# A change to a kernel

A Trainium2 kernel in raw Bass. Each change is traced through the code before it is run; then its result is given, and at the end why.

## The inputs

From the reference program:

~~~python
kernel_name = 'mk_dlrm_tower_d1_rec_r8_d1bef4'
~~~

The reference program's inputs, by name, type and shape:

~~~text
dense_ctx: float32 [2048, 16]
ids: int32 [2048, 26]
tbl_0: float32 [1250, 32]
tbl_1: float32 [1250, 32]
tbl_2: float32 [125000, 32]
tbl_3: float32 [125000, 32]
tbl_4: float32 [1000, 32]
tbl_5: float32 [1250, 32]
tbl_6: float32 [1250, 32]
tbl_7: float32 [1000, 32]
tbl_8: float32 [1250, 32]
tbl_9: float32 [1000, 32]
tbl_10: float32 [1250, 32]
tbl_11: float32 [12500, 32]
tbl_12: float32 [1250, 32]
tbl_13: float32 [12500, 32]
tbl_14: float32 [1250, 32]
tbl_15: float32 [125000, 32]
tbl_16: float32 [1250, 32]
tbl_17: float32 [1250, 32]
tbl_18: float32 [1250, 32]
tbl_19: float32 [1000, 32]
tbl_20: float32 [125000, 32]
tbl_21: float32 [12500, 32]
tbl_22: float32 [125000, 32]
tbl_23: float32 [12500, 32]
tbl_24: float32 [1000, 32]
tbl_25: float32 [1250, 32]
W_top1: float32 [272, 512]
b_top1: float32 [512]
W_top2: float32 [512, 256]
b_top2: float32 [256]
W_top3: float32 [256, 1]
L0_rec_W1: float32 [128, 26, 26]
L0_rec_b1: float32 [128]
L0_rec_W2: float32 [128, 128, 26]
L0_rec_b2: float32 [128]
~~~

## The kernel

This version passes the check below.

~~~python
from contextlib import ExitStack
import concourse.bass as bass
from concourse import mybir
fp32 = mybir.dt.float32
int32 = mybir.dt.int32
ALU = mybir.AluOpType
ACT = mybir.ActivationFunctionType
NP = 128
B, F, K = 2048, 26, 32
H = 128
ND = 16
N1, N2 = 512, 256
TILES = B // NP
Q = NP // K
GROUPS = NP // Q
HALF = GROUPS // 2
UNIT = 4
UNITS = GROUPS // UNIT
BANK = 512
HF = F // 2
def tri(r):
    return r * (r + 1) // 2
NPAIR = tri(HF)
CONST = NPAIR
FIELD0 = 96
ROWS = FIELD0 + HF
ONE = F
TS = F + 1
PACK4 = [(0, 4), (4, 7)]
PACK2 = (7, 10)
PLAIN = (10, HF)
CROSS = [(0, 4), (4, 7), (7, 10), (10, 13)]
P4, P2, PX = 0, 4, 7
NPACK = PX + 4
V_ONE = 0
V_CROSS = 2
V_OTHER = V_CROSS + 4
V_PLAIN = V_OTHER + F
V_P4 = V_PLAIN + 2 * (HF - PLAIN[0])
V_P2 = V_P4 + 4
NV = V_P2 + 3
K4, K2, KX = 96 + tri(7), 64 + tri(10), 96 + HF
def build(nc, dense_ctx, ids, tables, W_top1, b_top1, W_top2, b_top2, W_top3, W1, b1, W2, b2, out):
    ctx = ExitStack()
    with ctx:
        def sb(name, shape, dt=fp32):
            return ctx.enter_context(nc.sbuf_tensor(name, shape, dt))
        def sem(name):
            return ctx.enter_context(nc.semaphore(name))
        idx = [sb(f"idx{n}", [NP, F], int32) for n in range(2)]
        emb = [sb(f"emb{n}", [NP, F * K]) for n in range(2)]
        embT = [sb(f"embT{n}", [NP, F * GROUPS]) for n in range(2)]
        diag = sb("diag", [NP, 2, GROUPS, Q, F + 1])
        PAIRS_SIZE, PACK_SIZE = 2 * HALF * 2 * ROWS, 2 * NPACK * NP
        work = sb("work", [NP, PAIRS_SIZE + PACK_SIZE])
        pairs = work[:, 0:PAIRS_SIZE].rearrange("p (n g c x) -> p n g c x", n=2, g=HALF, c=2)
        packs = work[:, PAIRS_SIZE:PAIRS_SIZE + PACK_SIZE].rearrange("p (n s b) -> p n s b", n=2, s=NPACK)
        t_area = sb("t_area", [NP, 2 * 2 * TS * NP])
        tsum = t_area[:, :].rearrange("p (n s b) -> p n s b", n=2, s=2 * TS)
        v = sb("v", [NP, NV, H])
        ident = sb("ident", [NP, NP])
        top1 = sb("top1", [NP, 2, N1])
        top1d = sb("top1d", [K, N1])
        top2 = sb("top2", [NP, N1 // NP, N2])
        top3 = sb("top3", [NP, N2 // NP])
        bias2 = sb("bias2", [NP, N2 // NP])
        b2k = sb("b2k", [NP, 1])
        denseT = sb("denseT", [K, B])
        z = sb("z", [NP, 2, NP])
        h1 = sb("h1", [NP, N1 // NP, NP])
        h2 = sb("h2", [NP, N2 // NP, NP])
        y = sb("y", [1, B])
        moved = work[:, 0:F * F * HF].rearrange("p (c x y z) -> p c x y z", c=2, x=HF, y=F)
        assert F * F * HF <= PAIRS_SIZE + PACK_SIZE
        cut = [0]
        def part_of_t_area(size):
            cut[0] += size
            assert cut[0] <= 2 * 2 * TS * NP
            return t_area[:, cut[0] - size:cut[0]]
        w2raw = part_of_t_area(H * F).rearrange("p (i m) -> p i m", m=F)
        w2T = part_of_t_area(F * H).rearrange("p (m h) -> p m h", h=H)
        extra = part_of_t_area(2 * F * NPAIR).rearrange("p (c y x) -> p c y x", c=2, y=F)
        w1raw = part_of_t_area(F * F).rearrange("p (r c) -> p r c", c=F)
        w1p = part_of_t_area(2 * (NPAIR + 1)).rearrange("p (c x) -> p c x", c=2)
        w1s = part_of_t_area(2 * F * HF).rearrange("p (c y z) -> p c y z", c=2, y=F)
        dense, dense_q = (v[:, s:s + TILES * K // H, :].rearrange("p s (t c) -> p (s t) c", c=K) for s in (0, 4))
        psum = ctx.enter_context(nc.psum_tensor("psum", [NP, 8, BANK], fp32))
        z_ps, h1_ps, h2_ps, y_ps = (psum[:, n, :] for n in range(4, 8))
        w1_in, w2_in, b1_in, b2_in = sem("w1_in"), sem("w2_in"), sem("b1_in"), sem("b2_in")
        dense_in, top_in = sem("dense_in"), sem("top_in")
        idx_in = [sem(f"idx_in{n}") for n in range(2)]
        gathered = [sem(f"gathered{n}") for n in range(2)]
        ident_zero, ident_ready = sem("ident_zero"), sem("ident_ready")
        dense_pad = sem("dense_pad")
        dve_own = sem("dve_own")
        sym_ready = sem("sym_ready")
        prep_full = sem("prep_full")
        prep_out = sem("prep_out")
        extra_ready = sem("extra_ready")
        consts_ready = sem("consts_ready")
        embT_ready, diag_ready = sem("embT_ready"), sem("diag_ready")
        pairs_ready = sem("pairs_ready")
        packs_ready = sem("packs_ready")
        t_full, t_out = sem("t_full"), sem("t_out")
        z_full, z_out = sem("z_full"), sem("z_out")
        h1_full, h1_out = sem("h1_full"), sem("h1_out")
        h2_full, h2_out = sem("h2_full"), sem("h2_out")
        y_full, y_out = sem("y_full"), sem("y_out")
        stored = sem("stored")
        ROWS_IN = 16 * F
        w2T_jobs = [range(m, min(m + 4, F)) for m in range(0, F, 4)]
        v_jobs = []
        for c in range(2):
            for nu in range(0, HF, 4):
                v_jobs.append([("other", c, a, V_OTHER + c * HF + a, CONST + 1, 0) for a in range(nu, min(nu + 4, HF))])
        for c in range(2):
            own = []
            for j, (lo, hi) in enumerate(PACK4):
                own += [("own", c, mu, V_P4 + mu - lo, tri(mu + 1), 32 * (2 * c + j)) for mu in range(lo, hi)]
            own += [("own", c, mu, V_P2 + mu - PACK2[0], tri(mu + 1), 64 * c) for mu in range(*PACK2)]
            own += [("own", c, mu, V_PLAIN + c * (HF - PLAIN[0]) + mu - PLAIN[0], tri(mu + 1), 0) for mu in range(*PLAIN)]
            v_jobs += [own[n:n + 4] for n in range(0, len(own), 4)]
        for j, (lo, hi) in enumerate(CROSS):
            v_jobs.append([("cross", 0, nu, V_CROSS + nu - lo, HF, 32 * j) for nu in range(lo, hi)])
        v_jobs.append([("one", c, 0, V_ONE + c, NPAIR + 1 - c, 0) for c in range(2)])
        AFTER_W2T = len(w2T_jobs)
        AFTER_MOVED = AFTER_W2T + F
        PREPS = AFTER_MOVED + len(v_jobs)
        def prep_bank(n):
            return psum[:, 4 + n % 4, :]
        block = ctx.enter_context(nc.Block())
        @block.sync
        def _(eng):
            def load_idx(t, n):
                eng.dma_start(idx[n][:, :], ids[bass.ts(t, NP), :]).then_inc(idx_in[n], 16)
            load_idx(0, 0)
            load_idx(1, 1)
            eng.dma_start(w2raw.rearrange("p i m -> p (i m)"), W2.rearrange("h i m -> h (i m)")).then_inc(w2_in, 16)
            eng.dma_start(w1raw.rearrange("p r c -> p (r c)"), W1.rearrange("h r c -> h (r c)")).then_inc(w1_in, 16)
            for c in range(2):
                eng.dma_start(w1p[:, c, NPAIR:NPAIR + 1], b1.rearrange("(h o) -> h o", o=1)).then_inc(b1_in, 16)
            eng.dma_start(b2k[:, :], b2.rearrange("(h o) -> h o", o=1)).then_inc(b2_in, 16)
            eng.wait_ge(dense_pad, 1)
            eng.dma_start(dense[:, :, 0:ND], dense_ctx.rearrange("(t p) c -> p t c", p=NP)).then_inc(dense_in, 16)
            eng.dma_start(top1[:, :, :], W_top1[0:2 * H, :].rearrange("(a p) n -> p a n", p=NP)).then_inc(top_in, 16)
            eng.dma_start(top1d[0:ND, :], W_top1[2 * H:2 * H + ND, :]).then_inc(top_in, 16)
            eng.dma_start(top1d[ND:ND + 1, :], b_top1.rearrange("(o n) -> o n", o=1)).then_inc(top_in, 16)
            eng.dma_start(top2[:, :, :], W_top2.rearrange("(a p) n -> p a n", p=NP)).then_inc(top_in, 16)
            eng.dma_start(top3[:, :], W_top3.rearrange("(p a) o -> p (a o)", p=NP)).then_inc(top_in, 16)
            eng.dma_start(bias2[:, :], b_top2.rearrange("(p a) -> p a", p=NP)).then_inc(top_in, 16)
            with eng.Fori(1, TILES // 2) as i:
                for n in range(2):
                    eng.wait_ge(gathered[n], ROWS_IN * i)
                    load_idx(2 * i + n, n)
            eng.wait_ge(y_out, TILES)
            eng.dma_start(out.rearrange("b o -> o b"), y[:, :]).then_inc(stored, 16)
            eng.wait_ge(stored, 16)
        LOADS_TOP = 6
        @block.gpsimd
        def _(eng):
            eng.memset(ident[:, :], 0.0).then_inc(ident_zero, 1)
            eng.wait_ge(ident_zero, 1)
            eng.affine_select(out=ident[:, :], in_=ident[:, :], compare_op=ALU.not_equal, fill=1.0, base=0,
                              pattern=[[-1, NP]], channel_multiplier=1).then_inc(ident_ready, 1)
            def gather(i, n):
                eng.wait_ge(idx_in[n], 16 * i + 16)
                eng.nop(nofuse=True)
                for f in range(F):
                    eng.indirect_dma_start(
                        emb[n][:, f * K:(f + 1) * K], None, tables[f],
                        bass.IndirectOffsetOnAxis(ap=idx[n][:, f:f + 1], axis=0),
                    ).then_inc(gathered[n], 16)
            gather(0, 0)
            gather(0, 1)
            with eng.Fori(1, TILES // 2) as i:
                for n in range(2):
                    eng.wait_ge(embT_ready, 2 * i + n - 1)
                    gather(i, n)
        @block.vector
        def _(eng):
            own = 0
            nc.vector.memset(dense, 1.0).then_inc(dense_pad, 1)
            nc.vector.memset(extra, 0.0)
            nc.vector.memset(diag[:, :, :, :, :], 0.0).then_inc(dve_own, 1)
            own += 1
            eng.wait_ge(dve_own, own)
            for q in range(Q):
                part = slice(K * q, K * q + K)
                nc.vector.memset(diag[part, :, :, q, ONE], 1.0)
            eng.wait_ge(w1_in, 16)
            diagonal = w1raw.rearrange("p r c -> p (r c)")[:, 0:F * F:F + 1]
            nc.vector.tensor_scalar(diagonal, diagonal, 0.5, None, ALU.mult).then_inc(dve_own, 1)
            own += 1
            eng.wait_ge(dve_own, own)
            w1t = w1raw.rearrange("p r c -> p c r")
            for c in range(2):
                mine = slice(HF * c, HF * c + HF)
                for o in range(2):
                    rows = slice(HF * (c ^ o), HF * (c ^ o) + HF)
                    nc.vector.tensor_tensor(w1s[:, c, HF * o:HF * o + HF, :], w1raw[:, rows, mine],
                                            w1t[:, rows, mine], ALU.add)
                for r in range(HF):
                    rows, cols = HF * c + r, slice(HF * c, HF * c + r + 1)
                    last = nc.vector.tensor_tensor(w1p[:, c, tri(r):tri(r) + r + 1], w1raw[:, rows, cols],
                                                   w1t[:, rows, cols], ALU.add)
            last.then_inc(sym_ready, 1)
            eng.wait_ge(dense_in, 16)
            nc.vector.transpose(dense_q.rearrange("p t c -> p (t c)"), dense.rearrange("p t c -> p (t c)"))\
                .then_inc(dve_own, 1)
            own += 1
            eng.wait_ge(dve_own, own)
            for q in range(Q):
                dst = denseT[0:ND + 1, :].rearrange("p (t q g) -> p q t g", q=Q, g=GROUPS)[:, q]
                last = nc.vector.tensor_copy(dst, dense_q[K * q:K * q + ND + 1, :, :])
            last.then_inc(dve_own, 1)
            own += 1
            eng.wait_ge(dve_own, own)
            nc.vector.memset(v[:, :, :], 0.0)
            eng.wait_ge(b2_in, 16)
            nc.vector.tensor_scalar(b2k[:, :], b2k[:, :], float(K), None, ALU.mult).then_inc(consts_ready, 1)
            eng.wait_ge(prep_out, AFTER_MOVED)
            for c in range(2):
                m = moved[:, c]
                halves = bass.AP(m.tensor, m.offset, [list(m.ap[0]), [F * HF + 1, HF], [HF, F]])
                last = nc.vector.tensor_scalar(halves, halves, 0.5, None, ALU.mult)
            last.then_inc(dve_own, 1)
            own += 1
            eng.wait_ge(dve_own, own)
            for c in range(2):
                by_x = moved[:, c].rearrange("p x y z -> p y z x")
                for r in range(HF):
                    at = tri(r)
                    last = nc.vector.tensor_tensor(extra[:, c, r + 1:F, at:at + r + 1], moved[:, c, r, r + 1:F, 0:r + 1],
                                                   by_x[:, r + 1:F, r, 0:r + 1], ALU.add)
                    if r:
                        last = nc.vector.tensor_copy(extra[:, c, r, at:at + r], by_x[:, r, r, 0:r])
            last.then_inc(extra_ready, 1)
            eng.wait_ge(extra_ready, 1)
            nc.vector.memset(pairs[:, :, :, 0, CONST:FIELD0], 1.0)
            nc.vector.memset(pairs[:, :, :, 1, CONST:ROWS], 1.0)
            nc.vector.memset(packs, 0.0).then_inc(dve_own, 1)
            own += 1
            eng.wait_ge(dve_own, own)
            def tile(t, i, n):
                eng.wait_ge(gathered[n], ROWS_IN * i + ROWS_IN)
                if not (isinstance(t, int) and t < 2):
                    eng.wait_ge(diag_ready, t - 1)
                nc.vector.transpose(embT[n][:, :], emb[n][:, :]).then_inc(embT_ready, 1)
                eng.wait_ge(embT_ready, t + 1)
                e = embT[n][:, :].rearrange("p (m g) -> p g m", g=GROUPS)
                for half in range(2):
                    if not (isinstance(t, int) and t < 1):
                        eng.wait_ge(t_full, UNITS * t - UNITS + (UNITS // 2) * (half + 1))
                    g = slice(HALF * half, HALF * half + HALF)
                    for c in range(2):
                        for r in range(HF):
                            f = HF * c + r
                            nc.vector.tensor_tensor(pairs[:, half, :, c, tri(r):tri(r) + r + 1], e[:, g, HF * c:f + 1],
                                                    e[:, g, f:f + 1].broadcast_to([NP, HALF, r + 1]), ALU.mult)
                    nc.vector.tensor_copy(pairs[:, half, :, 0, FIELD0:ROWS], e[:, g, 0:HF]).then_inc(pairs_ready, 1)
                if not (isinstance(t, int) and t < 2):
                    eng.wait_ge(z_full, t - 1)
                eng.wait_ge(t_out, UNITS * t + UNITS)
                for c in range(2):
                    s = c * TS + c * HF
                    for j, (lo, hi) in enumerate(PACK4):
                        at = 32 * (2 * c + j)
                        nc.vector.tensor_copy(packs[at:at + tri(hi), n, P4:P4 + hi - lo, :],
                                              tsum[0:tri(hi), n, s + lo:s + hi, :])
                    lo, hi = PACK2
                    nc.vector.tensor_copy(packs[64 * c:64 * c + tri(hi), n, P2:P2 + hi - lo, :],
                                          tsum[0:tri(hi), n, s + lo:s + hi, :])
                for j, (lo, hi) in enumerate(CROSS):
                    last = nc.vector.tensor_copy(packs[32 * j:32 * j + HF, n, PX:PX + hi - lo, :],
                                                 tsum[FIELD0:ROWS, n, HF + lo:HF + hi, :])
                last.then_inc(packs_ready, 1)
            tile(0, 0, 0)
            tile(1, 0, 1)
            with eng.Fori(1, TILES // 2) as i:
                for n in range(2):
                    tile(2 * i + n, i, n)
        @block.scalar
        def _(eng):
            for n, ms in enumerate(w2T_jobs):
                eng.wait_ge(prep_full, n + 1)
                nc.scalar.copy(w2T[:, ms[0]:ms[-1] + 1, :].rearrange("p m h -> p (m h)"),
                               prep_bank(n)[:, 0:len(ms) * H]).then_inc(prep_out, 1)
            for x in range(F):
                n = AFTER_W2T + x
                eng.wait_ge(prep_full, n + 1)
                nc.scalar.copy(moved[:, x // HF, x % HF].rearrange("p y z -> p (y z)"), prep_bank(n)[:, 0:F * HF])\
                    .then_inc(prep_out, 1)
            eng.wait_ge(consts_ready, 1)
            for n, job in enumerate(v_jobs, AFTER_MOVED):
                eng.wait_ge(prep_full, n + 1)
                if job[0][0] == "own" or job[0][0] == "one":
                    for a, (_, _, _, s, rows, at) in enumerate(job):
                        last = nc.scalar.copy(v[at:at + rows, s, :], prep_bank(n)[0:rows, a * H:(a + 1) * H])
                else:
                    _, _, _, s, rows, at = job[0]
                    last = nc.scalar.copy(v[at:at + rows, s:s + len(job), :].rearrange("p s h -> p (s h)"),
                                          prep_bank(n)[0:rows, 0:len(job) * H])
                last.then_inc(prep_out, 1)
            def fill_diag(t, n):
                eng.wait_ge(embT_ready, t + 1)
                if not (isinstance(t, int) and t < 2):
                    eng.wait_ge(t_full, UNITS * t - UNITS)
                for q in range(Q):
                    part = slice(K * q, K * q + K)
                    last = nc.scalar.copy(diag[part, n, :, q, 0:F],
                                          embT[n][part, :].rearrange("p (m g) -> p g m", g=GROUPS))
                last.then_inc(diag_ready, 1)
            def unit_out(t, n, u):
                if u == 0 and not (isinstance(t, int) and t < 2):
                    eng.wait_ge(z_full, t - 1)
                    eng.wait_ge(packs_ready, t - 1)
                eng.wait_ge(t_full, UNITS * t + u + 1)
                src = psum[0:ROWS, 2 * (u % 2):2 * (u % 2) + 2, :].rearrange("p a (b c) -> p (a b) c", b=2)
                src = src[:, :, 0:Q * 2 * TS].rearrange("p g (q s) -> p g q s", q=Q)
                dst = tsum[0:ROWS, n].rearrange("p s (q g) -> p g q s", q=Q)[:, UNIT * u:UNIT * u + UNIT]
                nc.scalar.copy(dst, src).then_inc(t_out, 1)
            def z_move(t):
                if not (isinstance(t, int) and t < 1):
                    eng.wait_ge(h1_full, t)
                eng.wait_ge(z_full, t + 1)
                nc.scalar.copy(z[:, 0, :], z_ps[:, 0:NP])
                nc.scalar.activation(z[:, 1, :], z_ps[:, NP:2 * NP], ACT.Identity, bias=b2k[:, 0:1]).then_inc(z_out, 1)
            def h1_move(t):
                if not (isinstance(t, int) and t < 1):
                    eng.wait_ge(h2_full, t)
                eng.wait_ge(h1_full, t + 1)
                nc.scalar.activation(h1[:, :, :].rearrange("p a b -> p (a b)"), h1_ps, ACT.Relu).then_inc(h1_out, 1)
            def h2_move(t):
                if not (isinstance(t, int) and t < 1):
                    eng.wait_ge(y_full, t)
                eng.wait_ge(h2_full, t + 1)
                for a in range(N2 // NP):
                    last = nc.scalar.activation(h2[:, a, :], h2_ps[:, a * NP:(a + 1) * NP], ACT.Relu,
                                                bias=bias2[:, a:a + 1])
                last.then_inc(h2_out, 1)
            def y_move(t):
                eng.wait_ge(y_full, t + 1)
                nc.scalar.copy(y[0:1, bass.ts(t, NP)], y_ps[0:1, 0:NP]).then_inc(y_out, 1)
            def step(t, n):
                known = isinstance(t, int)
                if not known or t < TILES:
                    for u in range(UNITS // 2):
                        unit_out(t, n, u)
                if not known or t >= 2:
                    h1_move(t - 2)
                if not known or t < TILES:
                    for u in range(UNITS // 2, UNITS):
                        unit_out(t, n, u)
                if not known or t >= 2:
                    h2_move(t - 2)
                if not known or t + 1 < TILES:
                    fill_diag(t + 1, 1 - n)
                if not known or 1 <= t <= TILES:
                    z_move(t - 1)
                if not known or t >= 2:
                    y_move(t - 2)
            eng.wait_ge(top_in, 16 * LOADS_TOP)
            fill_diag(0, 0)
            for t in range(4):
                step(t, t % 2)
            with eng.Fori(2, TILES // 2 - 1) as i:
                for n in range(2):
                    step(2 * i + n, n)
            for t in range(TILES - 2, TILES + 2):
                step(t, t % 2)
        @block.tensor
        def _(eng):
            def free_bank(n):
                if n >= 4:
                    eng.wait_ge(prep_out, n - 3)
            eng.wait_ge(ident_ready, 1)
            eng.wait_ge(w2_in, 16)
            for n, ms in enumerate(w2T_jobs):
                free_bank(n)
                for a, m in enumerate(ms):
                    last = nc.tensor.transpose(prep_bank(n)[:, a * H:(a + 1) * H], w2raw[:, :, m], ident[:, :])
                last.then_inc(prep_full, 1)
            eng.wait_ge(sym_ready, 1)
            for x in range(F):
                n = AFTER_W2T + x
                eng.wait_ge(prep_out, max(n - 3, x // 4 + 1))
                nc.tensor.matmul(prep_bank(n)[:, 0:F * HF], w2T[:, x, :],
                                 w1s[:, x // HF].rearrange("p y z -> p (y z)"),
                                 start=True, stop=True).then_inc(prep_full, 1)
            eng.wait_ge(b1_in, 32)
            eng.wait_ge(extra_ready, 1)
            for n, job in enumerate(v_jobs, AFTER_MOVED):
                free_bank(n)
                for a, (what, c, third, _, rows, _) in enumerate(job):
                    dst = prep_bank(n)[0:rows, a * H:(a + 1) * H]
                    if what == "one":
                        last = nc.tensor.matmul(dst, w1p[:, c, 0:rows], ident[:, :], start=True, stop=True)
                    elif what == "cross":
                        last = nc.tensor.matmul(dst, w1s[:, c, HF + third, 0:rows], ident[:, :], start=True, stop=True)
                    else:
                        y_local = third + HF * (what == "other")
                        m = HF * c + third if what == "own" else HF * (1 - c) + third
                        nc.tensor.matmul(dst, w1p[:, c, 0:rows], w2T[:, m, :], start=True, stop=False)
                        pr = min(rows, NPAIR)
                        last = nc.tensor.matmul(prep_bank(n)[0:pr, a * H:(a + 1) * H], extra[:, c, y_local, 0:pr],
                                                ident[:, :], start=False, stop=True)
                last.then_inc(prep_full, 1)
            def t_units(t, n, half):
                eng.wait_ge(pairs_ready, 2 * t + half + 1)
                if half == 0:
                    eng.wait_ge(diag_ready, t + 1)
                for u in range(half * UNITS // 2, (half + 1) * UNITS // 2):
                    if not (isinstance(t, int) and UNITS * t + u < 2):
                        eng.wait_ge(t_out, UNITS * t + u - 1)
                    for j in range(UNIT):
                        g = UNIT * u + j
                        at = (j % 2) * (BANK // 2)
                        dst = psum[0:ROWS, 2 * (u % 2) + j // 2, at:at + Q * 2 * TS]
                        dst = dst.rearrange("p (q s) -> p q s", q=Q)
                        for c in range(2):
                            last = nc.tensor.matmul(dst[:, :, c * TS:(c + 1) * TS], pairs[:, half, g % HALF, c, :],
                                                    diag[:, n, g, :, :], start=True, stop=True)
                    last.then_inc(t_full, 1)
            def cin(t, n):
                eng.wait_ge(packs_ready, t + 1)
                if isinstance(t, int) and t == 0:
                    eng.wait_ge(prep_out, PREPS)
                else:
                    eng.wait_ge(z_out, t)
                terms = [(V_ONE + c, tsum, c * TS + ONE, NPAIR + 1 - c) for c in range(2)]
                terms += [(V_CROSS + a, packs, PX + a, KX) for a in range(4)]
                for a, (s, src, slot, rows) in enumerate(terms):
                    nc.tensor.matmul(z_ps[:, 0:NP], v[0:rows, s, :], src[0:rows, n, slot, :],
                                     start=(a == 0), stop=(a == len(terms) - 1))
                terms = []
                for c in range(2):
                    terms += [(V_OTHER + c * HF + nu, tsum, c * TS + (1 - c) * HF + nu, CONST + 1) for nu in range(HF)]
                    terms += [(V_PLAIN + c * (HF - PLAIN[0]) + mu - PLAIN[0], tsum, c * TS + c * HF + mu, NPAIR)
                              for mu in range(*PLAIN)]
                terms += [(V_P4 + a, packs, P4 + a, K4) for a in range(4)]
                terms += [(V_P2 + a, packs, P2 + a, K2) for a in range(3)]
                for a, (s, src, slot, rows) in enumerate(terms):
                    last = nc.tensor.matmul(z_ps[:, NP:2 * NP], v[0:rows, s, :], src[0:rows, n, slot, :],
                                            start=(a == 0), stop=(a == len(terms) - 1))
                last.then_inc(z_full, 1)
            def layer1(t):
                eng.wait_ge(z_out, t + 1)
                if not (isinstance(t, int) and t < 1):
                    eng.wait_ge(h1_out, t)
                for a in range(N1 // NP):
                    dst = h1_ps[:, a * NP:(a + 1) * NP]
                    cols = slice(a * NP, (a + 1) * NP)
                    for s in range(2):
                        nc.tensor.matmul(dst, top1[:, s, cols], z[:, s, :], start=(s == 0), stop=False)
                    last = nc.tensor.matmul(dst, top1d[0:ND + 1, cols], denseT[0:ND + 1, bass.ts(t, NP)],
                                            start=False, stop=True)
                last.then_inc(h1_full, 1)
            def layer2(t):
                eng.wait_ge(h1_out, t + 1)
                if not (isinstance(t, int) and t < 1):
                    eng.wait_ge(h2_out, t)
                for a in range(N2 // NP):
                    for s in range(N1 // NP):
                        last = nc.tensor.matmul(h2_ps[:, a * NP:(a + 1) * NP], top2[:, s, a:N2:N2 // NP],
                                                h1[:, s, :], start=(s == 0), stop=(s == N1 // NP - 1))
                last.then_inc(h2_full, 1)
            def layer3(t):
                eng.wait_ge(h2_out, t + 1)
                if not (isinstance(t, int) and t < 1):
                    eng.wait_ge(y_out, t)
                for s in range(N2 // NP):
                    last = nc.tensor.matmul(y_ps[0:1, 0:NP], top3[:, s:s + 1], h2[:, s, :],
                                            start=(s == 0), stop=(s == N2 // NP - 1))
                last.then_inc(y_full, 1)
            def step(t, n):
                known = isinstance(t, int)
                if not known or t < TILES:
                    t_units(t, n, 0)
                if not known or t >= 2:
                    layer1(t - 2)
                if not known or t < TILES:
                    t_units(t, n, 1)
                if not known or t >= 2:
                    layer2(t - 2)
                if not known or 1 <= t <= TILES:
                    cin(t - 1, 1 - n)
                if not known or t >= 2:
                    layer3(t - 2)
            eng.wait_ge(consts_ready, 1)
            eng.wait_ge(top_in, 16 * LOADS_TOP)
            for t in range(4):
                step(t, t % 2)
            with eng.Fori(2, TILES // 2) as i:
                for n in range(2):
                    step(2 * i + n, n)
            for t in range(TILES, TILES + 2):
                step(t, t % 2)
def kernel(**inputs):
    import numpy as np
    import concourse.bacc as bacc
    from concourse.bass_utils import run_bass_kernel_spmd
    nc = bacc.Bacc("TRN2", target_bir_lowering=False, num_devices=1)
    arrays = {}
    def dram(name):
        a = np.ascontiguousarray(inputs[name])
        arrays[f"in_{name}"] = a
        return nc.dram_tensor(f"in_{name}", a.shape, mybir.dt.from_np(a.dtype), kind="ExternalInput").ap()
    out = nc.dram_tensor("out_y", (B, 1), fp32, kind="ExternalOutput").ap()
    build(nc, dram("dense_ctx"), dram("ids"), [dram(f"tbl_{f}") for f in range(F)],
          dram("W_top1"), dram("b_top1"), dram("W_top2"), dram("b_top2"), dram("W_top3"),
          dram("L0_rec_W1"), dram("L0_rec_b1"), dram("L0_rec_W2"), dram("L0_rec_b2"), out)
    r = run_bass_kernel_spmd(nc, [arrays], core_ids=[0])
    return r.results[0]["out_y"]
~~~

## The check

Each version is built for the chip and then run in the instruction-level simulator with its race detector on. The run must end, and the outputs must be finite and agree with the reference within bounds. A version can fail by a data race, a semaphore race, a deadlock, NaN or inf, wrong values, a read of memory that it has not written, or a refusal by the build. The simulator fills memory that was never written with NaN and refuses most reads of bytes that still belong to an earlier tile. The race detector takes semaphore waits and drains, with what follows from them, as order. Queue order serves between TensorE's matmuls and transposes, except in the row-tile case below; on another engine it does not order a compute instruction's write after an earlier compute instruction's read, whatever the distance. It also counts as data races, when nothing orders them, two engines on one PSUM bank and 32-partition quadrant, reads included; two matmuls from different row tiles of one tiling mode into one bank and quadrant; and two Pool instructions in which different Q7 cores both read or both write the same 16 partitions, the cores being counted from each operand's start partition. A wait on an engine's compute instruction covers its earlier compute instructions. Most reads of SBUF or PSUM bytes last written under another tensor's name are refused, padding included.

## Change 1, to the kernel above

~~~diff
--- before.py
+++ after.py
@@ -72,17 +72,19 @@
         y = sb("y", [1, B])
         moved = work[:, 0:F * F * HF].rearrange("p (c x y z) -> p c x y z", c=2, x=HF, y=F)
         assert F * F * HF <= PAIRS_SIZE + PACK_SIZE
-        cut = [0]
-        def part_of_t_area(size):
-            cut[0] += size
-            assert cut[0] <= 2 * 2 * TS * NP
-            return t_area[:, cut[0] - size:cut[0]]
-        w2raw = part_of_t_area(H * F).rearrange("p (i m) -> p i m", m=F)
-        w2T = part_of_t_area(F * H).rearrange("p (m h) -> p m h", h=H)
-        extra = part_of_t_area(2 * F * NPAIR).rearrange("p (c y x) -> p c y x", c=2, y=F)
-        w1raw = part_of_t_area(F * F).rearrange("p (r c) -> p r c", c=F)
-        w1p = part_of_t_area(2 * (NPAIR + 1)).rearrange("p (c x) -> p c x", c=2)
-        w1s = part_of_t_area(2 * F * HF).rearrange("p (c y z) -> p c y z", c=2, y=F)
+        T_SIZE = 2 * TS * NP
+        cut = [0, 0]
+        def part_of_tsum(n, size):
+            cut[n] += size
+            assert cut[n] <= T_SIZE
+            return t_area[:, n * T_SIZE + cut[n] - size:n * T_SIZE + cut[n]]
+        w2raw = part_of_tsum(0, H * F).rearrange("p (i m) -> p i m", m=F)
+        w1raw = part_of_tsum(0, F * F).rearrange("p (r c) -> p r c", c=F)
+        w2T = part_of_tsum(1, F * H).rearrange("p (m h) -> p m h", h=H)
+        w1p = part_of_tsum(1, 2 * (NPAIR + 1)).rearrange("p (c x) -> p c x", c=2)
+        w1s = [part_of_tsum(1, F * HF).rearrange("p (y z) -> p y z", y=F) for c in range(2)]
+        extra0 = sb("extra0", [NP, F, NPAIR])
+        extra = [extra0[:, :, :], part_of_tsum(1, F * NPAIR).rearrange("p (y x) -> p y x", y=F)]
         dense, dense_q = (v[:, s:s + TILES * K // H, :].rearrange("p s (t c) -> p (s t) c", c=K) for s in (0, 4))
         psum = ctx.enter_context(nc.psum_tensor("psum", [NP, 8, BANK], fp32))
         z_ps, h1_ps, h2_ps, y_ps = (psum[:, n, :] for n in range(4, 8))
@@ -135,8 +137,8 @@
                 eng.dma_start(idx[n][:, :], ids[bass.ts(t, NP), :]).then_inc(idx_in[n], 16)
             load_idx(0, 0)
             load_idx(1, 1)
+            eng.dma_start(w1raw.rearrange("p r c -> p (r c)"), W1.rearrange("h r c -> h (r c)")).then_inc(w1_in, 16)
             eng.dma_start(w2raw.rearrange("p i m -> p (i m)"), W2.rearrange("h i m -> h (i m)")).then_inc(w2_in, 16)
-            eng.dma_start(w1raw.rearrange("p r c -> p (r c)"), W1.rearrange("h r c -> h (r c)")).then_inc(w1_in, 16)
             for c in range(2):
                 eng.dma_start(w1p[:, c, NPAIR:NPAIR + 1], b1.rearrange("(h o) -> h o", o=1)).then_inc(b1_in, 16)
             eng.dma_start(b2k[:, :], b2.rearrange("(h o) -> h o", o=1)).then_inc(b2_in, 16)
@@ -180,13 +182,6 @@
         def _(eng):
             own = 0
             nc.vector.memset(dense, 1.0).then_inc(dense_pad, 1)
-            nc.vector.memset(extra, 0.0)
-            nc.vector.memset(diag[:, :, :, :, :], 0.0).then_inc(dve_own, 1)
-            own += 1
-            eng.wait_ge(dve_own, own)
-            for q in range(Q):
-                part = slice(K * q, K * q + K)
-                nc.vector.memset(diag[part, :, :, q, ONE], 1.0)
             eng.wait_ge(w1_in, 16)
             diagonal = w1raw.rearrange("p r c -> p (r c)")[:, 0:F * F:F + 1]
             nc.vector.tensor_scalar(diagonal, diagonal, 0.5, None, ALU.mult).then_inc(dve_own, 1)
@@ -197,13 +192,19 @@
                 mine = slice(HF * c, HF * c + HF)
                 for o in range(2):
                     rows = slice(HF * (c ^ o), HF * (c ^ o) + HF)
-                    nc.vector.tensor_tensor(w1s[:, c, HF * o:HF * o + HF, :], w1raw[:, rows, mine],
+                    nc.vector.tensor_tensor(w1s[c][:, HF * o:HF * o + HF, :], w1raw[:, rows, mine],
                                             w1t[:, rows, mine], ALU.add)
                 for r in range(HF):
                     rows, cols = HF * c + r, slice(HF * c, HF * c + r + 1)
                     last = nc.vector.tensor_tensor(w1p[:, c, tri(r):tri(r) + r + 1], w1raw[:, rows, cols],
                                                    w1t[:, rows, cols], ALU.add)
             last.then_inc(sym_ready, 1)
+            nc.vector.memset(diag[:, :, :, :, :], 0.0).then_inc(dve_own, 1)
+            own += 1
+            eng.wait_ge(dve_own, own)
+            for q in range(Q):
+                part = slice(K * q, K * q + K)
+                nc.vector.memset(diag[part, :, :, q, ONE], 1.0)
             eng.wait_ge(dense_in, 16)
             nc.vector.transpose(dense_q.rearrange("p t c -> p (t c)"), dense.rearrange("p t c -> p (t c)"))\
                 .then_inc(dve_own, 1)
@@ -215,14 +216,15 @@
             last.then_inc(dve_own, 1)
             own += 1
             eng.wait_ge(dve_own, own)
-            nc.vector.memset(v[:, :, :], 0.0)
+            nc.vector.memset(v[:, V_CROSS:V_CROSS + 4, :], 0.0)
+            nc.vector.memset(v[:, V_P4:V_P2 + 3, :], 0.0)
             eng.wait_ge(b2_in, 16)
             nc.vector.tensor_scalar(b2k[:, :], b2k[:, :], float(K), None, ALU.mult).then_inc(consts_ready, 1)
             eng.wait_ge(prep_out, AFTER_MOVED)
             for c in range(2):
-                m = moved[:, c]
-                halves = bass.AP(m.tensor, m.offset, [list(m.ap[0]), [F * HF + 1, HF], [HF, F]])
-                last = nc.vector.tensor_scalar(halves, halves, 0.5, None, ALU.mult)
+                for x in range(HF):
+                    halves = moved[:, c, x, x:F, x]
+                    last = nc.vector.tensor_scalar(halves, halves, 0.5, None, ALU.mult)
             last.then_inc(dve_own, 1)
             own += 1
             eng.wait_ge(dve_own, own)
@@ -230,10 +232,11 @@
                 by_x = moved[:, c].rearrange("p x y z -> p y z x")
                 for r in range(HF):
                     at = tri(r)
-                    last = nc.vector.tensor_tensor(extra[:, c, r + 1:F, at:at + r + 1], moved[:, c, r, r + 1:F, 0:r + 1],
+                    last = nc.vector.tensor_tensor(extra[c][:, r + 1:F, at:at + r + 1], moved[:, c, r, r + 1:F, 0:r + 1],
                                                    by_x[:, r + 1:F, r, 0:r + 1], ALU.add)
+                    nc.vector.memset(extra[c][:, r, at + r:at + r + 1], 0.0)
                     if r:
-                        last = nc.vector.tensor_copy(extra[:, c, r, at:at + r], by_x[:, r, r, 0:r])
+                        last = nc.vector.tensor_copy(extra[c][:, r, at:at + r], by_x[:, r, r, 0:r])
             last.then_inc(extra_ready, 1)
             eng.wait_ge(extra_ready, 1)
             nc.vector.memset(pairs[:, :, :, 0, CONST:FIELD0], 1.0)
@@ -288,19 +291,19 @@
             for x in range(F):
                 n = AFTER_W2T + x
                 eng.wait_ge(prep_full, n + 1)
-                nc.scalar.copy(moved[:, x // HF, x % HF].rearrange("p y z -> p (y z)"), prep_bank(n)[:, 0:F * HF])\
-                    .then_inc(prep_out, 1)
-            eng.wait_ge(consts_ready, 1)
-            for n, job in enumerate(v_jobs, AFTER_MOVED):
-                eng.wait_ge(prep_full, n + 1)
-                if job[0][0] == "own" or job[0][0] == "one":
-                    for a, (_, _, _, s, rows, at) in enumerate(job):
-                        last = nc.scalar.copy(v[at:at + rows, s, :], prep_bank(n)[0:rows, a * H:(a + 1) * H])
-                else:
-                    _, _, _, s, rows, at = job[0]
-                    last = nc.scalar.copy(v[at:at + rows, s:s + len(job), :].rearrange("p s h -> p (s h)"),
-                                          prep_bank(n)[0:rows, 0:len(job) * H])
-                last.then_inc(prep_out, 1)
+                nc.scalar.copy(moved[:, x // HF, x % HF, x % HF:F, :].rearrange("p y z -> p (y z)"),
+                               prep_bank(n)[:, 0:(F - x % HF) * HF]).then_inc(prep_out, 1)
+            def v_out():
+                for n, job in enumerate(v_jobs, AFTER_MOVED):
+                    eng.wait_ge(prep_full, n + 1)
+                    if job[0][0] == "own" or job[0][0] == "one":
+                        for a, (_, _, _, s, rows, at) in enumerate(job):
+                            last = nc.scalar.copy(v[at:at + rows, s, :], prep_bank(n)[0:rows, a * H:(a + 1) * H])
+                    else:
+                        _, _, _, s, rows, at = job[0]
+                        last = nc.scalar.copy(v[at:at + rows, s:s + len(job), :].rearrange("p s h -> p (s h)"),
+                                              prep_bank(n)[0:rows, 0:len(job) * H])
+                    last.then_inc(prep_out, 1)
             def fill_diag(t, n):
                 eng.wait_ge(embT_ready, t + 1)
                 if not (isinstance(t, int) and t < 2):
@@ -360,8 +363,13 @@
                 if not known or t >= 2:
                     y_move(t - 2)
             eng.wait_ge(top_in, 16 * LOADS_TOP)
+            eng.wait_ge(consts_ready, 1)
             fill_diag(0, 0)
-            for t in range(4):
+            for u in range(UNITS):
+                unit_out(0, 0, u)
+            v_out()
+            fill_diag(1, 1)
+            for t in range(1, 4):
                 step(t, t % 2)
             with eng.Fori(2, TILES // 2 - 1) as i:
                 for n in range(2):
@@ -384,27 +392,28 @@
             for x in range(F):
                 n = AFTER_W2T + x
                 eng.wait_ge(prep_out, max(n - 3, x // 4 + 1))
-                nc.tensor.matmul(prep_bank(n)[:, 0:F * HF], w2T[:, x, :],
-                                 w1s[:, x // HF].rearrange("p y z -> p (y z)"),
+                nc.tensor.matmul(prep_bank(n)[:, 0:(F - x % HF) * HF], w2T[:, x, :],
+                                 w1s[x // HF][:, x % HF:F, :].rearrange("p y z -> p (y z)"),
                                  start=True, stop=True).then_inc(prep_full, 1)
-            eng.wait_ge(b1_in, 32)
-            eng.wait_ge(extra_ready, 1)
-            for n, job in enumerate(v_jobs, AFTER_MOVED):
-                free_bank(n)
-                for a, (what, c, third, _, rows, _) in enumerate(job):
-                    dst = prep_bank(n)[0:rows, a * H:(a + 1) * H]
-                    if what == "one":
-                        last = nc.tensor.matmul(dst, w1p[:, c, 0:rows], ident[:, :], start=True, stop=True)
-                    elif what == "cross":
-                        last = nc.tensor.matmul(dst, w1s[:, c, HF + third, 0:rows], ident[:, :], start=True, stop=True)
-                    else:
-                        y_local = third + HF * (what == "other")
-                        m = HF * c + third if what == "own" else HF * (1 - c) + third
-                        nc.tensor.matmul(dst, w1p[:, c, 0:rows], w2T[:, m, :], start=True, stop=False)
-                        pr = min(rows, NPAIR)
-                        last = nc.tensor.matmul(prep_bank(n)[0:pr, a * H:(a + 1) * H], extra[:, c, y_local, 0:pr],
-                                                ident[:, :], start=False, stop=True)
-                last.then_inc(prep_full, 1)
+            def make_v():
+                eng.wait_ge(b1_in, 32)
+                eng.wait_ge(extra_ready, 1)
+                for n, job in enumerate(v_jobs, AFTER_MOVED):
+                    free_bank(n)
+                    for a, (what, c, third, _, rows, _) in enumerate(job):
+                        dst = prep_bank(n)[0:rows, a * H:(a + 1) * H]
+                        if what == "one":
+                            last = nc.tensor.matmul(dst, w1p[:, c, 0:rows], ident[:, :], start=True, stop=True)
+                        elif what == "cross":
+                            last = nc.tensor.matmul(dst, w1s[c][:, HF + third, 0:rows], ident[:, :], start=True, stop=True)
+                        else:
+                            y_local = third + HF * (what == "other")
+                            m = HF * c + third if what == "own" else HF * (1 - c) + third
+                            nc.tensor.matmul(dst, w1p[:, c, 0:rows], w2T[:, m, :], start=True, stop=False)
+                            pr = min(rows, NPAIR)
+                            last = nc.tensor.matmul(prep_bank(n)[0:pr, a * H:(a + 1) * H], extra[c][:, y_local, 0:pr],
+                                                    ident[:, :], start=False, stop=True)
+                    last.then_inc(prep_full, 1)
             def t_units(t, n, half):
                 eng.wait_ge(pairs_ready, 2 * t + half + 1)
                 if half == 0:
@@ -435,7 +444,7 @@
                 terms = []
                 for c in range(2):
                     terms += [(V_OTHER + c * HF + nu, tsum, c * TS + (1 - c) * HF + nu, CONST + 1) for nu in range(HF)]
-                    terms += [(V_PLAIN + c * (HF - PLAIN[0]) + mu - PLAIN[0], tsum, c * TS + c * HF + mu, NPAIR)
+                    terms += [(V_PLAIN + c * (HF - PLAIN[0]) + mu - PLAIN[0], tsum, c * TS + c * HF + mu, tri(mu + 1))
                               for mu in range(*PLAIN)]
                 terms += [(V_P4 + a, packs, P4 + a, K4) for a in range(4)]
                 terms += [(V_P2 + a, packs, P2 + a, K2) for a in range(3)]
@@ -488,7 +497,9 @@
                     layer3(t - 2)
             eng.wait_ge(consts_ready, 1)
             eng.wait_ge(top_in, 16 * LOADS_TOP)
-            for t in range(4):
+            step(0, 0)
+            make_v()
+            for t in range(1, 4):
                 step(t, t % 2)
             with eng.Fori(2, TILES // 2) as i:
                 for n in range(2):
~~~

### Trace

1. Hunks in order.
 - Layout: `t_area` is carved per tsum half. Half 0 holds `w2raw` and `w1raw`; half 1 holds `w2T`, `w1p`, two `w1s` and `extra[1]`. `extra[0]` is the new buffer `extra0`.
 - Sync: the W1 load precedes the W2 load (`w1_in`, `w2_in`).
 - Vector: the `memset(extra)` is gone; the `diag` memsets move behind `sym_ready`; `v` is zeroed only in slots 2:6 and 38:45; `halves` becomes 13 slices per c; a one-column memset is added in `extra`.
 - Scalar: `moved` copies only y ≥ x; the v copies become `v_out()`; the `consts_ready` wait moves; tile 0's `unit_out` runs before `v_out`.
 - Tensor: narrower prep matmuls; `make_v()` runs after `step(0, 0)`; PLAIN terms read `tri(mu + 1)` rows.

2. Sizes. `T_SIZE` = 2·27·128 = 6912. Half 0: 3328 + 676 = 4004. Half 1: 3328 + 184 + 338 + 338 + 2366 = 6554. Both asserts hold. `extra0` adds 26·91·4 = 9464 bytes. In bytes: idx 208, emb 6656, embT 6656, diag 27648, work 39168, t_area 55296, v 23040, ident 512, top1/top1d/top2 10240, small 20, denseT 8192, z/h1/h2 4096, y 8192, extra0 9464: 199388. The Trainium skill's SBUF page gives about 208 KiB usable, 212992, so over 13 KiB stays free.

3. Load order. Each load has its own semaphore, and the waits `w1_in` 16 and `w2_in` 16 remain. The swap alters nothing else.

4. Vector counters. The diagonal scaling now makes `dve_own` 1, the diag memset 2, the transpose 3, the denseT copies 4; each wait uses the same `own`. The ONE memsets follow the wait for 2. Does TensorE see them? It waits `diag_ready`, raised by ScalarE after `embT_ready`, a later VectorE increment; the chain covers them.

5. Is any byte of `extra` read unwritten, now that the big memset is gone? For `own` with y = mu, the reader takes 0:tri(mu+1). Every r < mu writes `extra[c][:, r + 1:F, at:at + r + 1]`, which includes row mu. At r = mu, columns at:at+mu come from the copy and at+mu from the memset. For mu = 0, that memset is column 0; for mu = 6, columns 0:21 come from r < 6, 21:27 from the copy, 27 from the memset; for mu = 12, the end is 78 + 12 + 1 = 91. For `other`, y ≥ 13 lies in every r+1:F, so all 91 columns exist. The increment sits on the copy at c = 1, r = 12, after the last memset on the queue. All bytes are covered.

6. Is any `moved` entry with y < x still read? ScalarE writes moved[x, x:26, :]. `halves` takes y from x. `moved[:, c, r, r + 1:F, 0:r + 1]` has y > r. `by_x[:, r + 1:F, r, 0:r + 1]` has x ≤ r < y, and `by_x[:, r, r, 0:r]` has x < r = y. None is. Only the x = z entries need halving, as before; those below y = x went unused. The prep matmul width runs from 26·13 = 338 at x = 0 to 14·13 = 182 at x = 12, and the copy reads exactly that width. At x = 13, `x % HF` is 0 again and c is 1.

7. Partial zeroing of `v`. Slots: ONE 0–1, CROSS 2–5, OTHER 6–31, PLAIN 32–37, P4 38–41, P2 42–44. ONE is written over 92 and 91 rows and read over 92 and 91. OTHER is 92 and 92. PLAIN is written over 66, 78, 91 rows and now read over `tri(mu + 1)`, the same counts; the dropped rows were zero weights. CROSS (109 rows), P4 (124), P2 (119) have gaps, and exactly these are zeroed. K of 66, 78 and 91 all exceed 64 and start at partition 0, so no smaller row tile enters the z bank.

8. Slots 0–7 first held `dense` and `dense_q`. Could ScalarE overwrite them while VectorE reads? `consts_ready` follows the denseT copies, and ScalarE waits for it before `fill_diag(0, 0)`, hence before `v_out`. It also orders the CROSS and packed zero memsets ahead of the ScalarE writes.

9. Does the interleaving deadlock? VectorE waits `prep_out` 33 (7 + 26), which needs TensorE's transposes and prep matmuls, `sym_ready` and ScalarE's w2T and moved copies, and nothing of `make_v`. It then raises `extra_ready`, `embT_ready` 1 and `pairs_ready` 1 and 2, then waits `t_out` 8. TensorE, after `consts_ready` and top loads, runs `step(0, 0)`: `pairs_ready` 1, `diag_ready` 1, units 0–7 with `t_out` at most 6. ScalarE does `fill_diag(0, 0)`, then eight `unit_out`, giving `t_out` 8. Only then do `make_v` and `v_out` trade banks: the first v job, n = 33, waits `prep_out` 30, already met, and so on to PREPS. ScalarE then fills diag 1; `step(1)` on TensorE needs `diag_ready` 2 and `pairs_ready` 3. VectorE reaches tile 1 after `t_out` 8, with `t_full` waits 4 and 8 met. Cin(0) waits `packs_ready` 1 and PREPS. No cycle appears. From t = 1 each step is unchanged; the last trips keep their counts.

10. Do tile 0's tsum writes hit prep data still needed by `make_v`? `unit_out(0, 0, u)` writes elements 0:6912, holding `w2raw` and `w1raw`. TensorE's reads of `w2raw` ended before `prep_full` 7, which ScalarE waited for. VectorE's reads of `w1raw` precede `consts_ready`. Everything `make_v` reads in `t_area` (`w2T`, `w1p`, `w1s`, `extra[1]`) lies at 6912 and above; `extra0` and `ident` are buffers of their own. So half 0 is dead by then.

11. The mirror case: `unit_out(1, 1, 0)` writes half 1. It waits `t_full` 9, raised by a matmul behind `make_v` on TensorE's queue; the PE skill page says matmuls complete in program order, and `v_out` also waited for every `prep_full`. VectorE's writes there precede `embT_ready` 2, and the bias DMA is covered by TensorE's `b1_in` 32. Ordered.

12. PSUM. t units use banks 0–3; prep uses 4–7, shared with z, h1, h2 and y. `prep_out` PREPS precedes the first z matmul, and the h1, h2 and y matmuls come later on TensorE. No two engines meet in a bank unordered.

13. Weighing. The riskiest new access is `unit_out` for tile 0 overwriting half of the prep area before the v matrices exist; the split into halves with `extra0` outside, plus the `consts_ready` and `prep_full` waits, closes it. The next is the unzeroed `extra`, closed by the column count of step 5. No fault stands, so a pass is expected.

Verdict before the run: it passes the check (chance of passing: 93 in 100).

### Result

The version passed the check.

## Why change 1 passed

A near version read memory that it had not written, or went out of bounds:

~~~text
RuntimeError: Attempt to read data for sbuf tensor v (id: 15) accessed memory that's partially uninitialized
~~~

From that version to this one:

~~~diff
--- before.py
+++ after.py
@@ -445,5 +445,5 @@
                 for c in range(2):
                     terms += [(V_OTHER + c * HF + nu, tsum, c * TS + (1 - c) * HF + nu, CONST + 1) for nu in range(HF)]
-                    terms += [(V_PLAIN + c * (HF - PLAIN[0]) + mu - PLAIN[0], tsum, c * TS + c * HF + mu, NPAIR)
+                    terms += [(V_PLAIN + c * (HF - PLAIN[0]) + mu - PLAIN[0], tsum, c * TS + c * HF + mu, tri(mu + 1))
                               for mu in range(*PLAIN)]
                 terms += [(V_P4 + a, packs, P4 + a, K4) for a in range(4)]
~~~

The place most easily broken is the reduced clearing of `v`. The kernel above cleared every slot with `memset(v[:, :, :], 0.0)`, so its `NPAIR` (91) row reads of the PLAIN slots met zeros wherever no weight had been copied.

This version clears only slots 2 to 5 and 38 to 44. PLAIN, slots 32 to 37, holds just the rows that ScalarE copies: `tri(mu + 1)`, which is 66, 78 and 91 for mu = 10, 11, 12.

The line that keeps it right is the PLAIN term in `cin`, whose row count is now `tri(mu + 1)`, so the matmul reads exactly the written rows. The near version differs only there, keeping `NPAIR`: it would read rows 66 to 90 and 78 to 90 of the mu = 10 and 11 slots, which nothing has written; `dense` and `dense_q` touch only slots 0 to 7. Its message names `v` as "partially uninitialized"; the slot is not named, but the PLAIN read is the only line that differs from the version that passed, so it is the one refused.

The shorter reads drop only zero weights. The other uncleared slots match too: ONE 92 and 91, OTHER 92. The deciding rule, that unwritten memory must as a rule not be read, is the check's, and the message applies it.

A run on a chip: not run.

The trace in hindsight. The forecast was right. Step 7 decided it: it listed each `v` slot, matched written rows with read rows, and found that PLAIN is "now read over `tri(mu + 1)`, the same counts", with the dropped rows zero. The near version's failure confirms that this pairing was the live risk, although step 13 named tile 0's `unit_out` as the riskiest access and left `v` out of its ranking. The pass settles, in the build and the simulator, the doubts on the uncleared `extra` (step 5), the trimmed `moved` (step 6), the ordering of tile 0 with `make_v` (steps 9 to 11) and space (step 2, 199388 bytes). No step rested on left-out lines.

To carry over. When a whole-buffer clear is narrowed to some slots, compare for every other slot the rows written with the rows each later matmul reads, since a read that was harmlessly over zeros becomes a read of unwritten memory.
